# A change to a kernel

A Trainium2 kernel in raw Bass. Each change is traced through the code before it is run; then its result is given, and at the end why.

## The inputs

From the reference program:

~~~python
kernel_name = 'mk_seq_preln_d1_jaxref_r4_0ed402'
~~~

The reference program's inputs, by name, type and shape:

~~~text
L0_attn_x: float32 [4, 1024, 256]
L0_attn_Wq: float32 [256, 256]
L0_attn_bq: float32 [256]
L0_attn_Wk: float32 [256, 256]
L0_attn_bk: float32 [256]
L0_attn_Wv: float32 [256, 256]
L0_attn_bv: float32 [256]
L0_attn_Wo: float32 [256, 256]
L0_attn_bo: float32 [256]
L0_ffn_norm_weight: float32 [256]
L0_ffn_gate_weight: bfloat16 [8, 256]
L0_ffn_gate_bias: bfloat16 [8]
L0_ffn_mlp1_weight: bfloat16 [8, 512, 256]
L0_ffn_mlp1_bias: bfloat16 [8, 512]
L0_ffn_mlp2_weight: bfloat16 [8, 256, 256]
L0_ffn_mlp2_bias: bfloat16 [8, 256]
~~~

## The kernel

This version passes the check below. Parts that the changes do not touch are left out, as marked.

~~~python
# ... lines 1 to 3 stand in the diff
FP32 = mybir.dt.float32
FP32R = mybir.dt.float32r
BF16 = mybir.dt.bfloat16
INT32 = mybir.dt.int32
ALU = mybir.AluOpType
ACT = mybir.ActivationFunctionType
AX_X = mybir.AxisListType.X
P = 128
B, L, E = 4, 1024, 256
H, HD = 16, 16
NE, TOPK, FI = 8, 2, 256
LIMIT, ALPHA, EPS = 7.0, 1.702, 1e-5
CT = E // P
TT = L // P
HG = 4
NG = H // HG
KT = L // P
STEPS = NG * KT
# ... lines 22 to 27 stand in the diff
BLOCKS = 2 * FI // P
SROWS = 6 * HD
MROWS = 2
VW = HD + 1
# ... lines 32 to 34 left out
def looped(value):
    return not isinstance(value, int)
def block_kernel(nc, x, wqk, bqk, wv, bv, wo, bo, nw, gate, gate_b, w1, b1r, w2, b2, rope, ident_in, heads_in, rank_in, tri_in, lanes_in, ones_in,
                 out, safe_score=SAFE_SCORE):
# ... lines 39 to 49 stand in the diff
    def place(table, half, *stages):
        table.setdefault(divmod(half, 2), []).extend(stages)
    for st in ("x_in", "stats1", "rstd1", "xn"):
        place(PREP, AT[st], (st, 0))
    for a in range(2):
        place(PREP, AT[f"xT{a}"], ("xT", a))
        place(PREP, AT[f"v{a}"], ("v", a))
    for a in range(4):
        h = AT[f"qk{a}"]
        place(PREP, h, ("qk", a))
        for st in ("rope", "part1", "length", "part2", "part3"):
            place(PREP, h + AT[st], (st, a))
# ... lines 62 to 84 stand in the diff
    for i in range(4 * NCH + 2):
        tile = [(j % 4, j // 4) for j in (i, i - 1, i - 2)]
        if i < 4 * NCH:
            HEAD += [("qk", *tile[0])]
        if i >= 2:
            HEAD += [("length", *tile[2]), ("part2", *tile[2]), ("part3", *tile[2])]
# ... lines 91 to 100 left out
        if i == 3:
            HEAD += [("xT", 0, 1), ("xT", 1, 1)]
        if 1 <= i <= 4 * NCH:
            HEAD += [("part1", *tile[1])]
        if i < 4 * NCH:
# ... lines 106 to 112 stand in the diff
    LATE_FILLS = sum(st in FILLS for at, l in EXPERTS.items() for st, _ in l if at[0] >= STEPS)
    class Beside:
        def at(self, base, b, n, prep, post):
            self.n, self.last = base, None
            if looped(base) or base:
                for step in range(STEPS):
                    for half in range(2):
                        for _ in self.stages(b, n, step, half, prep, post, False):
                            pass
                self.n = base
        def stages(self, b, n, step, place, prep, post, late):
            todo = []
            after, before, before2 = (b + 1, n), ((b, n - 1) if n else (b - 1, NCH - 1)), (b - 1, n)
            if late:
                todo += [(st, a, before2) for st, a in EXPERTS.get((step + STEPS, place), [])]
            if prep:
                todo += [(st, a, after) for st, a in PREP.get((step, place), [])]
            if post:
                todo += [(st, a, before) for st, a in POST.get((step, place), [])]
                todo += [(st, a, before) for st, a in EXPERTS.get((step, place), [])]
            for st, a, (batch, chunk) in todo:
                k = (self.n, self.last, False)
                if st in FILLS:
                    self.n, self.last = self.n + 1, (st, a, NCH * batch + chunk)
                elif st == "down" and not alone(NCH * batch + chunk):
                    self.last = (st, a, NCH * batch + chunk)
                yield st, a, batch, chunk, k
        def head(self):
            made = []
            for st, a, n in HEAD:
                k = (self.n, made[-HEAD_BANKS] if len(made) >= HEAD_BANKS else None, True)
                if st in FILLS:
                    made.append((st, a, n))
                    self.n, self.last = self.n + 1, made[-1]
                yield st, a, 0, n, k
    ctx = ExitStack()
    with ctx:
        def sb(name, shape, dt):
            return ctx.enter_context(nc.sbuf_tensor(name, shape, dt))
        def ps(name, shape, dt):
            return ctx.enter_context(nc.psum_tensor(name, shape, dt))
        def sem(name):
            return ctx.enter_context(nc.semaphore(name))
# ... lines 156 to 159 left out
        xs = [scratch(f"xs{n}", (SLOTS, E), BF16) for n in range(NCH)]
        ys = [scratch(f"ys{n}", (SLOTS, E), FP32) for n in range(NCH)]
        w2f = scratch("w2f", (NE, P, CT * E), FP32)
# ... lines 163 to 172 left out
        b1_sb = sb("b1_sb", [NE + 1, BLOCKS * P], BF16)
# ... lines 174 to 180 left out
        rank = sb("rank", [P, NE], FP32)
# ... lines 182 to 194 left out
        V = sb("V", [P, KT, H, VW], FP32)
# ... lines 196 to 207 left out
        nf = sb("nf", [P, TC, E], BF16)
        x2b = sb("x2b", [P, TC, E], BF16)
        nfT = sb("nfT", [P, CT, C], BF16)
        acc = sb("acc", [P, TC, E], FP32)
# ... lines 212 to 223 stand in the diff
        st1, st2 = sb("st1", [P, TC, 6], FP32), sb("st2", [P, TC, 6], FP32)
        mv1, mv2 = sb("mv1", [P, TC, 2], FP32), sb("mv2", [P, TC, 2], FP32)
        var1, rstd1, var2, rstd2, ss, ms, rrms, top1, top2, pickm, dtop, etop, w_1, w_2 = (
            sb(n, [P, TC], FP32) for n in ("var1", "rstd1", "var2", "rstd2", "ss", "ms", "rrms", "top1", "top2",
                                           "pickm", "dtop", "etop", "w_1", "w_2"))
# ... lines 229 to 237 left out
        chosen, slot2 = (sb(n, [P, TOPK, TC, NE], FP32) for n in ("chosen", "slot2"))
        sel = sb("sel", [P, TC, NE], BF16)
        rk = sb("rk", [P, (TC + 1) * NE], FP32)
        over = sb("over", [P, NE, TC], FP32)
# ... lines 242 to 248 stand in the diff
        wsel = sb("wsel", [P, 2, TOPK, TC], FP32)
        S = ps("S", [P, 2, 2 * C], FP32)
        OP = ps("OP", [P, C], FP32)
        U = ps("U", [P, 2, C], FP32)
        D = ps("D", [P, C], FP32)
        c_ld, c_late, c_set, c_set2, passed = (sem(n) for n in ("c_ld", "c_late", "c_set", "c_set2", "passed"))
        d_full = sem("d_full")
        x_ld, stat1, aggr1, var1_s, rstd1_s, xn_s, xnT_s = (
            sem(n) for n in ("x_ld", "stat1", "aggr1", "var1_s", "rstd1_s", "xn_s", "xnT_s"))
        qk_b, qk_sw, qk_cos, qk_sin, qk_rot, qk_p1, qk_sq, qk_r1, qk_p2, qk_p3 = (
            sem(n) for n in ("qk_b", "qk_sw", "qk_cos", "qk_sin", "qk_rot", "qk_p1", "qk_sq", "qk_r1", "qk_p2", "qk_p3"))
        scr_w = [sem("scr_w0"), sem("scr_w1")]
        nrm_red, nsq_s, nsqa_s, bound_s, flag_s = (sem(n) for n in ("nrm_red", "nsq_s", "nsqa_s", "bound_s", "flag_s"))
        vn_s, v_s = sem("vn_s"), sem("v_s")
        ex_ld = [sem("ex_ld0"), sem("ex_ld1")]
        ex_mm, ex_red, ex_t, m_set, m_w, m_zero = (sem(n) for n in ("ex_mm", "ex_red", "ex_t", "m_set", "m_w", "m_zero"))
        st_ld = [sem("st_ld0"), sem("st_ld1")]
        s_done, exp_done, av_done = sem("s_done"), sem("exp_done"), sem("av_done")
        o_ev, ot_s, rec_s, half_s, on_s = (sem(n) for n in ("o_ev", "ot_s", "rec_s", "half_s", "on_s"))
        x1_ld, x1_b, x1_s, stat2, aggr2, var2_s, rstd2_s, xc_s, ss_s, ms_s, rrms_s, nf_s, nfT_s = (
            sem(n) for n in ("x1_ld", "x1_b", "x1_s", "stat2", "aggr2", "var2_s", "rstd2_s", "xc_s", "ss_s", "ms_s",
                             "rrms_s", "nf_s", "nfT_s"))
# ... lines 271 to 278 stand in the diff
        N_LOADS, N_LATE = 6, 13
        N_CONST_SET2 = 10
        STACK = 16 * (2 * len(PRODUCTS) + 1)
        EX_STACK = 16 * 2 * len(PRODUCTS)
        GATES1 = 14
        RANKED, PLACED, TILED = GATES1 + 1, GATES1 + 10, GATES1 + 15
# ... lines 285 to 291 stand in the diff
            k, _, ahead = filling
            return (D[:, :], U[:, 0, :], U[:, 1, :], OP[:, :])[k % HEAD_BANKS] if ahead else D[:, :]
        def in_head(u):
            return not looped(u) and u < NCH
        def alone(u):
            return not looped(u) and u == B * NCH - 1
        def pair_banks(u, m):
            if alone(u):
                return ((U[:, :, :], S[:, 0, :].rearrange("p (q t) -> p q t", q=2))[m % 2],
                        S[:, 1, C * (m % 2):C * (m % 2 + 1)])
            return U[:, :, :], D[:, :]
# ... lines 303 to 309 stand in the diff
            for signal, value in waits:
                engine.wait_ge(signal, value)
                engine.sem_inc(passed, 1)
# ... lines 313 to 317 left out
        def run(engine, beside, stage, attend, start, turn):
            beside.at(0, 0, 0, False, False)
            for now in beside.head():
                stage(*now)
            start()
            turn(0)
            def body(b, prep, base):
                beside.at(base, b - 1, NCH - 1, True, looped(b) or b >= 1)
                for n in range(NCH):
                    w = NCH * b + n
                    for s in range(STEPS):
                        def aside(place):
                            for now in beside.stages(b, n, s, place, prep, looped(b) or w >= 1, looped(b) or w >= 2):
                                stage(*now)
                        attend(b, n, s, prep, aside)
                if prep:
                    turn(b + 1)
            body(0, True, FILLED0)
            with engine.Fori(1, B - 1) as b:
                body(b, True, FILLED1 + LOOP_FILLS * (b - 1))
            body(B - 1, False, FILLED3)
            beside.at(FILLED4, B - 1, NCH - 1, False, True)
            for step in range(FINAL + 1):
                for place in range(2):
                    attend(B, 0, step, False, None, place)
                    left = (B, 0, step, place, False, True, True) if step < STEPS else (B, 1, step - STEPS, place, False, False, True)
                    for now in beside.stages(*left):
                        stage(*now)
        block = ctx.enter_context(nc.Block())
        @block.sync
        def _(sp):
# ... lines 349 to 378 left out
            def stage(st, a, bb, n, filling):
                k, bank = filling[0], bank_of(filling)
# ... lines 381 to 385 left out
                elif st == "x_in":
                    if looped(u) or u >= 1:
                        sp.wait_ge(xn_s, TC * u)
                    sp.dma_start(X[:, :, :], x_v[bass.ds(u, 1)].rearrange("o p t c -> (o p) t c")).then_inc(x_ld, 16)
                elif st == "part3":
                    sp.wait_ge(qk_p3, 4 * u + a + 1)
                    ch = slice(P * (a % 2), P * (a % 2 + 1))
                    to = q_scr[bb, n, :, ch, :] if a < 2 else k_scr[bb, :, ch, C * n:C * (n + 1)]
                    sp.dma_start(to.rearrange("a p t -> p a t"), parts[:, a % 2, :, :]).then_inc(scr_w[a % 2], 16)
                elif st == "x1_in":
# ... lines 396 to 419 stand in the diff
                    sp.dma_start(ys[n][2 * P * a:2 * P * a + P * nt, :].rearrange("(q p) c -> p q c", p=P),
                                 ysb[:, a % 2, 0:E * nt].rearrange("p (q c) -> p q c", c=E)).then_inc(y_w[a % 2], 16)
                elif st == "final":
                    sp.wait_ge(x2_s, 2 * (u + 1))
                    sp.dma_start(out_v[bass.ds(u, 1)].rearrange("o p t c -> (o p) t c"), acc[:, :, :]).then_inc(out_w, 16)
            def attend(b, n, s, prep, aside, place=None):
                g, kt = divmod(s, KT)
# ... lines 427 to 434 stand in the diff
                    done = 2 * KT * (NG * (NCH * b + n) + g + 1)
                    if g < 2 or n == 0:
                        sp.wait_ge(s_done, done)
                        stack(b, n if g < 2 else n + 1, (g + 2) % NG, st_ld[g % 2], True)
                    elif prep:
                        wait_apart(sp, (s_done, done), (scr_w[0], 64 * (b + 2)), (scr_w[1], 64 * (b + 2)), (flag_s, b + 2))
# ... lines 441 to 469 left out
            run(sp, Beside(), stage, attend, lambda: None, turn)
            sp.wait_ge(out_w, 16 * B * NCH)
        @block.tensor
        def _(pe):
            mm = nc.tensor.matmul
# ... lines 475 to 481 stand in the diff
                u = NCH * bb + n
                if st in FILLS and filling[1]:
# ... lines 484 to 488 left out
                elif st == "xT":
                    pe.wait_ge(xn_s, TC * (u + 1))
                    for t in range(TC):
                        last = nc.tensor.transpose(bank[:, P * t:P * (t + 1)], xn[:, t, P * a:P * (a + 1)], ident[:, :])
                    last.then_inc(d_full, 1)
                elif st == "qk":
                    pe.wait_ge(xnT_s, 2 * (u + 1))
                    for c in range(CT):
                        last = mm(bank[:, :], wqk_sb[:, c, P * a:P * (a + 1)], xnT[:, c, :], start=c == 0, stop=c == CT - 1)
                    last.then_inc(d_full, 1)
                elif st == "length":
                    pe.wait_ge(qk_sq, 4 * u + a + 1)
                    mm(bank[:, :], same_head[:, :], sq[:, :], start=True, stop=True).then_inc(d_full, 1)
                elif st == "v":
                    for t in range(2):
                        for c in range(CT):
                            last = mm(bank[:, E * t:E * (t + 1)], xnT[:, c, P * (2 * a + t):P * (2 * a + t + 1)], wv_sb[:, c, :],
                                      start=c == 0, stop=c == CT - 1)
                    last.then_inc(d_full, 1)
                elif st == "wo":
                    pe.wait_ge(on_s, 2 * (u + 1))
                    for t in range(2):
                        tok = P * (2 * a + t)
                        for c in range(CT):
                            last = mm(bank[:, E * t:E * (t + 1)], Op[:, c, tok:tok + P], wo_sb[:, c, :],
                                      start=c == 0, stop=c == CT - 1)
                    last.then_inc(d_full, 1)
                elif st == "nfT":
                    pe.wait_ge(nf_s, TC * (u + 1))
                    for c in range(CT):
                        for t in range(TC):
                            last = nc.tensor.transpose(bank[:, :].bitcast(BF16)[:, C * c + P * t:C * c + P * (t + 1)],
                                                       nf[:, t, P * c:P * (c + 1)], identb[:, :])
                    last.then_inc(d_full, 1)
                elif st == "logits":
                    pe.wait_ge(nfT_s, u + 1)
                    for t in range(TC):
                        for c in range(CT):
                            last = mm(bank[:, NE * t:NE * (t + 1)], nfT[:, c, P * t:P * (t + 1)], gate_sb[:, c, :],
                                      start=c == 0, stop=c == CT - 1)
                    last.then_inc(d_full, 1)
                elif st == "rank":
                    pe.wait_ge(gating, GATING * u + GATES1)
                    each, width = sel[:, :, :].rearrange("p t e -> p (t e)"), TC * NE
                    mm(bank[:, 0:width], tri[:, :], each, start=True, stop=False)
                    for d in range(1, TC):
                        mm(bank[:, NE * d:width], ones[:, :], each[:, 0:width - NE * d], start=False, stop=d == TC - 1)
# ... lines 536 to 541 stand in the diff
                        last = nc.tensor.transpose(bank[0:NE, P * t:P * (t + 1)], comb[:, t, :], ident[:, :])
                    last.then_inc(d_full, 1)
                elif st == "b2":
                    pe.wait_ge(combT_s, u + 1)
                    for t in range(2):
                        tok = P * (2 * a + t)
# ... lines 548 to 558 stand in the diff
                    expert_up(a, u)
                elif st == "down":
                    if not alone(u):
                        pe.wait_ge(*read_of(*filling[1]))
                    expert_down(a, u)
# ... lines 564 to 591 stand in the diff
                for q in range(tiles_of(m)):
                    for k in range(4):
                        it, part = k // 2, (act_hi, act_lo)[k % 2]
                        r = FI * q + P * it
                        last = mm(bank[:, E * q:E * (q + 1)], part[:, m % 2, r:r + P], W2[:, 2 * (m % 2) + q, E * it:E * (it + 1)],
                                  start=k == 0, stop=k == 3)
                last.then_inc(m2_mm, 1)
            def scores(b, n, s, j2):
# ... lines 600 to 605 left out
                for i in range(2):
                    j = 2 * j2 + i
                    last = mm(S[:, j2, C * i:C * (i + 1)], Ks[0:SROWS + MROWS, g % 2, j, P * kt:P * (kt + 1)],
                              Qs[0:SROWS + MROWS, g % 2, j, :], start=True, stop=True)
                last.then_inc(s_done, 1)
            def values(b, n, s):
# ... lines 612 to 618 left out
                for j in range(HG):
                    last = mm(OP[32 * j:32 * j + VW, :], V[:, kt, HG * g + j, :], probs[:, s % 2, C * j:C * (j + 1)],
                              start=kt == 0, stop=kt == KT - 1)
                last.then_inc(av_done, 1)
            def attend(b, n, s, prep, aside, place=None):
# ... lines 624 to 633 left out
            def turn(b):
                wait_apart(pe, (flag_s, b + 1))
                flag = pe.value_load(exact_flag[0:1, bass.ds(b, 1)], min_val=0, max_val=1)
                with pe.If(flag > 0):
                    if not (isinstance(b, int) and b == 0):
                        wait_apart(pe, (exp_done, NCH * PAIRS * b))
                    for n in range(NCH):
                        for g in range(NG):
                            wait_apart(pe, (ex_ld[g % 2], EX_STACK * (4 * b + 2 * n + g // 2 + 1)))
                            for j in range(HG):
                                for t in range(TC):
# ... lines 645 to 647 left out
                                    for hf in range(2):
                                        last = mm(S[:, i % 2, C * hf:C * (hf + 1)], Qs[0:SROWS, g % 2, j, P * t:P * (t + 1)],
# ... lines 650 to 652 left out
                    for t in range(TT):
                        last = nc.tensor.transpose(S[0:H, 0, P * t:P * (t + 1)], mx[:, t, :], ident[:, :])
# ... lines 655 to 664 left out
        def _(act):
            def stage(st, a, bb, n, filling):
                k, bank = filling[0], bank_of(filling)
# ... lines 668 to 726 left out
            def attend(b, n, s, prep, aside, place=None):
# ... lines 728 to 736 left out
                if after:
                    exps(*after, 0)
                aside(0)
# ... lines 740 to 750 stand in the diff
            tt = nc.gpsimd.tensor_tensor
            def stage(st, a, bb, n, filling):
                k, bank = filling[0], bank_of(filling)
# ... lines 754 to 759 left out
                elif st == "rope":
                    cols, q = slice(C * n, C * (n + 1)), a % 2
                    if not in_head(u):
# ... lines 763 to 765 left out
                        tt(rot[:, q, :], qb[:, q, :], cos_sb[:, cols], ALU.mult).then_inc(qk_cos, 1)
                    pool.wait_ge(qk_sw, 4 * u + a + 1)
                    tt(sw[:, q, :], sw[:, q, :], sin_sb[:, cols], ALU.mult).then_inc(qk_sin, 1)
                    if not in_head(u):
                        pool.wait_ge(qk_cos, 4 * u + a + 1)
                        pool.wait_ge(qk_sin, 4 * u + a + 1)
                        tt(rot[:, q, :], rot[:, q, :], sw[:, q, :], ALU.add).then_inc(qk_rot, 1)
# ... lines 773 to 775 left out
                elif st == "guard" and n == NCH - 1:
                    wait_apart(pool, (nsq_s, bb + 1))
                    nc.gpsimd.partition_all_reduce(nsqa[:, :], nsq2[:, :], P, bass.bass_isa.ReduceOp.max).then_inc(nsqa_s, 1)
                elif st == "x1_b":
                    wait_apart(pool, (x1_ld, 16 * (u + 1)))
                    tt(X1s[:, n, :, :], X1s[:, n, :, :], bo_sb[:, None, :].to_broadcast([P, TC, E]), ALU.add).then_inc(x1_b, 1)
# ... lines 782 to 784 left out
                elif st == "rrms":
                    pool.wait_ge(ms_s, u + 1)
                    tt(rrms[:, :], ms[:, :], half_pow[:, :], ALU.pow).then_inc(rrms_s, 1)
                elif st == "lo":
                    i, w = NPAIR * u + a, FI * tiles_of(a)
                    if looped(u) or u or a >= 2:
                        pool.wait_ge(m2_mm, i - 1)
# ... lines 792 to 826 stand in the diff
            def norm_stats(src, st, mv, var, stat_s, aggr_s, var_s, u):
                for t in range(TC):
                    v.bn_stats(st[:, t, :], src[:, t, :]).then_inc(stat_s, 1)
# ... lines 830 to 833 left out
                v.tensor_scalar(var[:, :], mv[:, :, 1], EPS, None, ALU.add).then_inc(var_s, 1)
            def stage(st, a, bb, n, filling):
                k, bank = filling[0], bank_of(filling)
# ... lines 837 to 841 left out
                elif st == "weights":
# ... lines 843 to 847 left out
                    v.memset(oneh[:, :], 1.0).then_inc(c_set2, 1)
# ... lines 849 to 913 left out
                elif st == "ms":
                    dve.wait_ge(ss_s, TC * (u + 1))
                    v.tensor_scalar(ms[:, :], ss[:, :], 1.0 / E, EPS, ALU.mult, ALU.add).then_inc(ms_s, 1)
                elif st == "nf":
                    dve.wait_ge(rrms_s, u + 1)
                    if looped(u) or u:
                        dve.wait_ge(sc_s, 16 * TOPK * TC * u)
                    for t in range(TC):
                        v.scalar_tensor_tensor(nf[:, t, :], xc[:, n, t, :], rrms[:, t:t + 1], nw_sb[:, :],
                                               ALU.mult, ALU.mult).then_inc(nf_s, 1)
                elif st == "logits":
                    dve.wait_ge(d_full, k + 1)
                    v.tensor_tensor(lgb[:, :, :], bank[:, 0:TC * NE].rearrange("p (t e) -> p t e", e=NE),
                                    gate_b_sb[:, None, :].to_broadcast([P, TC, NE]), ALU.add).then_inc(gating, 1)
                elif st == "gates1":
                    gates1(u)
                elif st == "rank":
                    dve.wait_ge(d_full, k + 1)
                    place_slots(u, n, bank)
                elif st == "gates2":
                    gates2(u, n)
                elif st == "gx":
                    w = P * CT * tiles_of(a)
                    dve.wait_ge(d_full, k + 1)
# ... lines 938 to 945 stand in the diff
                elif st == "b2":
                    dve.wait_ge(d_full, k + 1)
                    if looped(u) or u:
                        dve.wait_ge(out_w, 16 * u)
                    v.tensor_copy(acc[:, 2 * a:2 * a + 2, :].rearrange("p t c -> p (t c)"), bank[:, :]).then_inc(acc_s, 1)
# ... lines 951 to 954 left out
            def chain(u, k):
                done = [k]
                def link(ins):
                    done[0] += 1
                    ins.then_inc(gating, 1)
                    dve.wait_ge(gating, GATING * u + done[0])
                    return done[0]
# ... lines 962 to 964 left out
            def gates1(u):
                link = chain(u, 1)
# ... lines 967 to 980 left out
            def place_slots(u, n, bank):
                link = chain(u, GATES1)
# ... lines 983 to 993 left out
                link(v.reduce_sum(pos_f[:, :], slot2[:, :, :, :].rearrange("p k t e -> p (k t) e"), AX_X))
                assert link(v.tensor_copy(pos[:, n, :], pos_f[:, :])) == PLACED
                order, lane = lanes[:, TC:TC + 2 * NPAIR], lanes[0:NE, TC + 2 * NPAIR:TC + 2 * NPAIR + 1]
                link(v.tensor_tensor(past[:, :, :], end[:, None, NE:2 * NE].to_broadcast([P, 2 * NPAIR, NE]),
                                     order[:, :, None].to_broadcast([P, 2 * NPAIR, NE]), ALU.is_le))
# ... lines 999 to 1005 stand in the diff
                dve.wait_ge(etop_s, u + 1)
                link(v.tensor_scalar(w_2[:, :], etop[:, :], 1.0, None, ALU.add))
                link(v.reciprocal(w_1[:, :], w_2[:, :]))
                link(v.tensor_tensor(w_2[:, :], w_1[:, :], etop[:, :], ALU.mult))
                link(v.tensor_scalar(wsel[:, n, 0, :], w_1[:, :], 0.5, None, ALU.mult))
                link(v.tensor_scalar(wsel[:, n, 1, :], w_2[:, :], 0.5, None, ALU.mult))
# ... lines 1012 to 1027 stand in the diff
                bank, output = pair_banks(u, m)
                if st == "up":
# ... lines 1030 to 1041 stand in the diff
                        dve.wait_ge(y_w[q], rows_in(u, m) - 16)
                    v.tensor_copy(ysb[:, q, 0:w], output[:, 0:w]).then_inc(y_s, 1)
                if st == "hidden":
                    dve.wait_ge(th_s, i + 1)
# ... lines 1046 to 1052 stand in the diff
                        if looped(u) or u or m >= 2:
                            dve.wait_ge(m2_mm, i - 1)
                        v.tensor_copy(act_hi[:, q, 0:w], l_sb[:, q, 0:w]).then_inc(hi_s, 1)
            def final(u, n):
                accv, x1v = (t[:, :, :].rearrange("p t c -> p (t c)") for t in (acc, X1s[:, n]))
                cb, xcv = (t[:, :, :].rearrange("p t c -> p (t c)") for t in (x2b, xc[:, n]))
                dve.wait_ge(comb2_s, TOPK * TC * (u + 1))
                v.tensor_copy(cb, accv).then_inc(cb_s, 1)
                dve.wait_ge(cb_s, u + 1)
                v.tensor_tensor(cb, cb, xcv, ALU.add).then_inc(fo_s, 1)
                dve.wait_ge(fo_s, u + 1)
                for hf in range(2):
                    r = slice(C * hf, C * (hf + 1))
                    v.tensor_tensor(accv[:, r], x1v[:, r], cb[:, r], ALU.add).then_inc(x2_s, 1)
# ... lines 1067 to 1083 left out
            def attend(b, n, s, prep, aside, place=None):
# ... lines 1085 to 1115 left out
def layouts(np, d):
    f = lambda n: np.asarray(d[n])
    wq, wk, wv, wo = (f(f"L0_attn_W{n}") for n in "qkvo")
    by_channel = lambda w: w.reshape(NG, HG, HD, -1).transpose(0, 2, 1, 3).reshape(E, -1)
    wq, wk, bq, bk = (by_channel(w) for w in (wq, wk, f("L0_attn_bq"), f("L0_attn_bk")))
    w1 = f("L0_ffn_mlp1_weight").reshape(NE, CT, P, 2, CT, P)
    w2 = f("L0_ffn_mlp2_weight").reshape(NE, E, CT, P)
# ... lines 1123 to 1141 left out
def constants(np):
# ... lines 1143 to 1148 left out
    return {
# ... lines 1150 to 1154 left out
        "lanes_in": np.concatenate([np.tile(P * np.arange(TC), (P, 1)), np.tile(np.arange(2 * NPAIR), (P, 1)), p[:, None]],
                                   axis=1).astype(np.float32),
# ... lines 1157 to 1171 left out
~~~

## The check

Each version is built for the chip and then run in the instruction-level simulator with its race detector on. The run must end, and the outputs must be finite and agree with the reference within bounds. A version can fail by a data race, a semaphore race, a deadlock, NaN or inf, wrong values, a read of memory that it has not written, or a refusal by the build. The simulator fills memory that was never written with NaN and refuses most reads of bytes that still belong to an earlier tile.

## Change 1, to the kernel above

~~~diff
--- before.py
+++ after.py
@@ -1,3 +1,4 @@
+import math
 from contextlib import ExitStack
 import concourse.bass as bass
 from concourse import mybir
@@ -22,6 +23,7 @@
 C = 512
 NCH = L // C
 TC = C // P
+SWISH_LIMIT = LIMIT * (1.0 + math.tanh(ALPHA * LIMIT / 2))
 NT = C * TOPK // P + NE - 1
 NPAIR = (NT + 1) // 2
 SLOTS = NT * P
@@ -39,11 +41,11 @@
     AT = {"x_in": 0, "stats1": 1, "rstd1": 1, "xn": 4, "xT0": 7, "xT1": 8, "qk0": 10, "qk1": 12, "qk2": 22,
           "qk3": 30, "rope": 2, "part1": 3, "length": 5, "part2": 7, "part3": 10, "v0": 37, "v1": 42, "guard":
           1, "flag": 8, "x1_in": 0, "x1_b": 7, "wo0": 13, "wo1": 14, "stats2": 15, "rstd2": 16, "xc": 17, "ss":
-          18, "ms": 18, "rrms": 20, "nf": 22, "nfT": 24, "logits": 26, "gates1": 26, "etop": 27, "rank": 30, "gates2": 30, "scatter": 33,
+          18, "ms": 18, "rrms": 20, "nf": 22, "nfT": 24, "logits": 26, "gates1": 26, "etop": 27, "rank": 30, "gates2": 30, "bias": 32,
           "combT": 34}
-    FFN0, PACE = 40, 6
-    WL, XG, TANH, HIDDEN, LO, DOWN, STORE = -4, -3, 3, 4, 5, 8, 9
-    UP = 2
+    SCATTER = 33
+    FFN0, PACE = 46, 6
+    W1L, XG, W2L, UP, TANH, HIDDEN, LO, DOWN, STORE = -8, -6, -2, 2, 3, 4, 5, 8, 9
     PREP = {}
     POST = {}
     EXPERTS = {}
@@ -62,23 +64,26 @@
     place(PREP, h + AT["length"] + AT["guard"], ("guard", 0))
     place(PREP, h + AT["length"] + AT["guard"] + AT["flag"], ("flag", 0))
     for st in ("x1_in", "x1_b", "stats2", "rstd2", "xc", "ss", "ms", "rrms", "nf", "nfT", "logits", "gates1", "etop",
-               "rank", "gates2", "scatter", "combT"):
+               "rank", "gates2", "bias", "combT"):
         place(POST, AT[st], (st, 0))
     for a in range(2):
         place(POST, AT[f"wo{a}"], ("wo", a))
+    for t in range(TC):
+        place(POST, SCATTER + t, ("scatter", t))
     for m in range(NPAIR):
         h = FFN0 + PACE * m
-        for st, off in (("wl", WL), ("xg", XG), ("gx", 0), ("up", UP), ("tanh", TANH), ("hidden", HIDDEN), ("lo", LO),
+        for st, off in (("w1l", W1L), ("xg", XG), ("w2l", W2L), ("gx", 0), ("up", UP), ("tanh", TANH), ("hidden", HIDDEN), ("lo", LO),
                         ("down", DOWN), ("store", STORE)):
             place(EXPERTS, h + off, (st, m))
     h = FFN0 + PACE * (NPAIR - 1) + DOWN
     for a in range(2):
         place(EXPERTS, h - 4 + 2 * a, ("b2", a))
-    place(EXPERTS, h + 2, ("gather", 0))
-    place(EXPERTS, h + 6, ("combine", 0))
-    place(EXPERTS, h + 7, ("final", 0))
-    FINAL = (h + 7) // 2
-    ORDER = ("gx", "up", "down", "tanh", "hidden", "lo", "store", "wl", "xg", "b2", "gather", "combine", "final")
+    for t in range(TC):
+        place(EXPERTS, h + 2 + t // 2 * 4 + t % 2, ("gather", t))
+        place(EXPERTS, h + 5 + t // 2 * 4 + t % 2, ("combine", t))
+    place(EXPERTS, h + 11, ("final", 0))
+    FINAL = (h + 11) // 2
+    ORDER = ("gx", "up", "down", "tanh", "hidden", "lo", "store", "w2l", "w1l", "xg", "b2", "gather", "combine", "final")
     for l in EXPERTS.values():
         l.sort(key=lambda e: (ORDER.index(e[0]), e[1]))
     HEAD = [("stats1", 0, 0), ("rstd1", 0, 0), ("xn", 0, 0), ("x_in", 0, 1), ("early", 0, 0), ("xT", 0, 0), ("xT", 1, 0)]
@@ -106,7 +111,7 @@
             HEAD += [("sum", *tile[0])]
     HEAD += [("guard", 0, 1), ("flag", 0, 1)]
     HEAD_BANKS = 4
-    FILLS = ("xT", "qk", "v", "length", "wo", "nfT", "logits", "rank", "combT", "b2", "gx")
+    FILLS = ("xT", "qk", "v", "length", "wo", "nfT", "logits", "rank", "bias", "combT", "b2", "gx")
     PREP_FILLS = sum(st in FILLS for l in PREP.values() for st, _ in l)
     POST_FILLS = sum(st in FILLS for l in POST.values() for st, _ in l)
     EARLY_FILLS = sum(st in FILLS for at, l in EXPERTS.items() for st, _ in l if at[0] < STEPS)
@@ -212,12 +217,13 @@
         combT = sb("combT", [NE, C], FP32)
         W1 = sb("W1", [P, 4, CT, BLOCKS * P], BF16)
         W2 = sb("W2", [P, 4, CT * E], FP32R)
-        xg = sb("xg", [P, 2, 2, E], BF16)
+        xg = sb("xg", [P, 4, 2, E], BF16)
         xgT = sb("xgT", [P, 2, 2 * CT * P], BF16)
         act_hi = sb("act_hi", [P, 2, C], FP32R)
         act_lo = sb("act_lo", [P, 2, C], FP32R)
         ysb = sb("ysb", [P, 2, C], FP32)
-        yg = sb("yg", [P, TC, TOPK, E], FP32)
+        yg = sb("yg", [P, 2, TOPK, E], FP32)
+        bT = sb("bT", [P, BLOCKS, 2 * NPAIR], FP32)
         g_sb = sb("g_sb", [P, 2, C], FP32)
         l_sb = sb("l_sb", [P, 2, C], FP32)
         th_sb = sb("th_sb", [P, 2, C], FP32)
@@ -242,7 +248,7 @@
         ends = [sb(f"ends{i}", [P, 2 * NE], FP32) for i in range(4)]
         past = sb("past", [P, 2 * NPAIR, NE], FP32)
         eid_f, eid_m = (sb(n, [P, 2 * NPAIR], FP32) for n in ("eid_f", "eid_m"))
-        eid = sb("eid", [P, 2 * NPAIR], INT32)
+        eid = sb("eid", [P, 2, 2 * NPAIR], INT32)
         oneh = sb("oneh", [NE + 1, 2 * NPAIR], BF16)
         pos_f = sb("pos_f", [P, TOPK * TC], FP32)
         pos = sb("pos", [P, 2, TOPK * TC], INT32)
@@ -271,8 +277,9 @@
         gating, dtop_s, etop_s, comb_s, combT_s, acc_s = (
             sem(n) for n in ("gating", "dtop_s", "etop_s", "comb_s", "combT_s", "acc_s"))
         w2_ld, w2_s, w2_w, xs_z, sc_s = (sem(n) for n in ("w2_ld", "w2_s", "w2_w", "xs_z", "sc_s"))
-        w_ld, xg_ld, y_w = ([sem(f"{n}{i}") for i in range(2)] for n in ("w_ld", "xg_ld", "y_w"))
-        yg_ld = [sem(f"yg_ld{t}") for t in range(TC)]
+        w1_ld, w2_in, y_w, yg_ld = ([sem(f"{n}{i}") for i in range(2)] for n in ("w1_ld", "w2_in", "y_w", "yg_ld"))
+        xg_ld = [sem(f"xg_ld{i}") for i in range(4)]
+        bT_s, lb_s = sem("bT_s"), sem("lb_s")
         xgT_s, m1_mm, g_s, l_s, th_s, t1_s, act_s, hi_s, lo_s, m2_mm, y_s, comb2_s = (
             sem(n) for n in ("xgT_s", "m1_mm", "g_s", "l_s", "th_s", "t1_s", "act_s", "hi_s", "lo_s", "m2_mm", "y_s", "comb2_s"))
         cb_s, fo_s, x2_s, out_w = sem("cb_s"), sem("fo_s"), sem("x2_s"), sem("out_w")
@@ -285,7 +292,7 @@
         GATING = TILED + 7
         PAIRS = 2 * STEPS
         same_head_f, tri_f = O[:, 0, 0:P], O[:, 1, 0:P]
-        w2_all = yg[:, :, :, :].rearrange("p t k c -> p (t k c)").bitcast(BF16).rearrange("p (e n) -> p e n", e=NE)
+        w2_all = yg[:, :, :, :].rearrange("p t k c -> p (t k c)").bitcast(BF16).rearrange("p (e n) -> p e n", e=4)
         x_v = x.rearrange("b (n t p) c -> (b n) p t c", p=P, t=TC)
         out_v = out.rearrange("b (n t p) c -> (b n) p t c", p=P, t=TC)
         def bank_of(filling):
@@ -303,7 +310,7 @@
         def tiles_of(m):
             return min(2, NT - 2 * m)
         def weights_in(u, m):
-            return 16 * (sum(2 * tiles_of(i) for i in range(m % 2, NPAIR, 2)) * u + sum(2 * tiles_of(i) for i in range(m % 2, m + 1, 2)))
+            return 16 * (sum(tiles_of(i) for i in range(m % 2, NPAIR, 2)) * u + sum(tiles_of(i) for i in range(m % 2, m + 1, 2)))
         def rows_in(u, m):
             return 16 * (NPAIR // 2 * u + m // 2 + 1)
         def wait_apart(engine, *waits):
@@ -396,24 +403,30 @@
                     if looped(bb) or bb:
                         sp.wait_ge(x2_s, 2 * (u - 1))
                     sp.dma_start(X1s[:, n, :, :], x_v[bass.ds(u, 1)].rearrange("o p t c -> (o p) t c")).then_inc(x1_ld, 16)
-                elif st == "wl":
-                    wait_apart(sp, (gating, GATING * u + TILED))
-                    if not looped(u) and u == 0 and a == 0:
-                        wait_apart(sp, (w2_w, 32))
-                    if looped(u) or u or a >= 2:
-                        wait_apart(sp, (m2_mm, NPAIR * u + a - 1))
+                elif st in ("w1l", "w2l"):
+                    if st == "w1l":
+                        wait_apart(sp, (gating, GATING * u + TILED))
+                        if looped(u) or u or a >= 2:
+                            wait_apart(sp, (m1_mm, NPAIR * u + a - 1))
+                    else:
+                        if not looped(u) and u == 0 and a == 0:
+                            wait_apart(sp, (w2_w, 32))
+                        if looped(u) or u or a >= 2:
+                            wait_apart(sp, (m2_mm, NPAIR * u + a - 1))
                     for q in range(tiles_of(a)):
                         t, to = 2 * a + q, 2 * (a % 2) + q
-                        e = sp.value_load(eid[0:1, t:t + 1], min_val=0, max_val=NE - 1)
-                        sp.dma_start(W1[:, to, :, :], w1[bass.ds(e, 1)].rearrange("o p c n -> (o p) c n")).then_inc(w_ld[a % 2], 16)
-                        sp.dma_start(W2[:, to, :].bitcast(FP32), w2f[bass.ds(e, 1)].rearrange("o p n -> (o p) n")).then_inc(w_ld[a % 2], 16)
+                        e = sp.value_load(eid[0:1, n, t:t + 1], min_val=0, max_val=NE - 1)
+                        if st == "w1l":
+                            sp.dma_start(W1[:, to, :, :], w1[bass.ds(e, 1)].rearrange("o p c n -> (o p) c n")).then_inc(w1_ld[a % 2], 16)
+                        else:
+                            sp.dma_start(W2[:, to, :].bitcast(FP32), w2f[bass.ds(e, 1)].rearrange("o p n -> (o p) n")).then_inc(w2_in[a % 2], 16)
                 elif st == "xg":
-                    sp.wait_ge(sc_s, 16 * TOPK * TC * (u + 1))
-                    if looped(u) or u or a >= 2:
-                        sp.wait_ge(xgT_s, NPAIR * u + a - 1)
+                    wait_apart(sp, (sc_s, 16 * TOPK * TC * (u + 1)))
+                    if looped(u) or u or a >= 4:
+                        wait_apart(sp, (xgT_s, NPAIR * u + a - 3))
                     nt = tiles_of(a)
-                    sp.dma_start(xg[:, a % 2, 0:nt, :], xs[n][2 * P * a:2 * P * a + P * nt, :].rearrange("(q p) c -> p q c", p=P)
-                                 ).then_inc(xg_ld[a % 2], 16)
+                    sp.dma_start(xg[:, a % 4, 0:nt, :], xs[n][2 * P * a:2 * P * a + P * nt, :].rearrange("(q p) c -> p q c", p=P)
+                                 ).then_inc(xg_ld[a % 4], 16)
                 elif st == "store":
                     sp.wait_ge(y_s, NPAIR * u + a + 1)
                     nt = tiles_of(a)
@@ -427,8 +440,8 @@
                 if aside is not None:
                     aside(0)
                     aside(1)
-                if isinstance(b, int) and b == 0 and n == 0 and s in (1, 3):
-                    i = s // 2
+                if isinstance(b, int) and b == 0 and n == 0 and s in (1, 7):
+                    i = s // 4
                     sp.wait_ge(w2_s, i + 1)
                     sp.dma_start(w2f[4 * i:4 * (i + 1)].rearrange("e p n -> p e n"), W2[:, :, :].bitcast(FP32)).then_inc(w2_w, 16)
                 if aside is not None and kt == KT - 1:
@@ -475,7 +488,7 @@
             def read_of(st, a, u):
                 return {"xT": (xnT_s, 2 * u + a + 1), "qk": (qk_b, 4 * u + a + 1), "length": (nrm_red, 4 * u + a + 1),
                         "v": (vn_s, 2 * u + a + 1), "wo": (x1_s, 2 * u + a + 1), "nfT": (nfT_s, u + 1),
-                        "down": (y_s, NPAIR * u + a + 1), "rank": (gating, GATING * u + RANKED), "gx": (xgT_s, NPAIR * u + a + 1),
+                        "down": (y_s, NPAIR * u + a + 1), "rank": (gating, GATING * u + RANKED), "gx": (xgT_s, NPAIR * u + a + 1), "bias": (bT_s, u + 1),
                         "logits": (gating, GATING * u + 1), "combT": (combT_s, u + 1), "b2": (acc_s, 2 * u + a + 1)}[st]
             def stage(st, a, bb, n, filling):
                 k, bank = filling[0], bank_of(filling)
@@ -536,6 +549,11 @@
                     for t in range(TC):
                         last = mm(bank[:, width:width + NE], ones[:, :], each[:, NE * t:NE * (t + 1)], start=t == 0, stop=t == TC - 1)
                     last.then_inc(d_full, 1)
+                elif st == "bias":
+                    pe.wait_ge(gating, GATING * u + TILED)
+                    for k in range(BLOCKS):
+                        last = mm(bank[:, 2 * NPAIR * k:2 * NPAIR * (k + 1)], b1_sb[:, P * k:P * (k + 1)], oneh[:, :], start=True, stop=True)
+                    last.then_inc(d_full, 1)
                 elif st == "combT":
                     pe.wait_ge(comb_s, u + 1)
                     for t in range(TC):
@@ -548,11 +566,11 @@
                         last = mm(bank[:, E * t:E * (t + 1)], combT[:, tok:tok + P], b2f[:, :], start=True, stop=True)
                     last.then_inc(d_full, 1)
                 elif st == "gx":
-                    pe.wait_ge(xg_ld[a % 2], rows_in(u, a))
+                    pe.wait_ge(xg_ld[a % 4], 16 * (NPAIR // 4 * u + a // 4 + 1))
                     for q in range(tiles_of(a)):
                         for c in range(CT):
                             i = CT * q + c
-                            last = nc.tensor.transpose(bank[:, :].bitcast(BF16)[:, P * i:P * (i + 1)], xg[:, a % 2, q, P * c:P * (c + 1)],
+                            last = nc.tensor.transpose(bank[:, :].bitcast(BF16)[:, P * i:P * (i + 1)], xg[:, a % 4, q, P * c:P * (c + 1)],
                                                        identb[:, :])
                     last.then_inc(d_full, 1)
                 elif st == "up":
@@ -564,28 +582,28 @@
             def expert_up(m, u):
                 i = NPAIR * u + m
                 pe.wait_ge(xgT_s, i + 1)
-                pe.wait_ge(w_ld[m % 2], weights_in(u, m))
+                pe.wait_ge(w1_ld[m % 2], weights_in(u, m))
                 if alone(u) and m == 0:
                     pe.wait_ge(exp_done, PAIRS * B * NCH)
                 if alone(u) and m >= 2:
-                    pe.wait_ge(l_s, i - 1)
+                    pe.wait_ge(lb_s, i - 1)
                 elif not alone(u) and (looped(u) or u or m):
-                    pe.wait_ge(l_s, i)
+                    pe.wait_ge(lb_s, i)
                 elif m == 0:
-                    pe.wait_ge(l_s, i)
+                    pe.wait_ge(lb_s, i)
                 bank, _ = pair_banks(u, m)
                 for q in range(tiles_of(m)):
                     for k in range(BLOCKS):
                         cols = slice(P * k, P * (k + 1))
-                        mm(bank[:, q, cols], b1_sb[:, cols], oneh[:, 2 * m + q:2 * m + q + 1].to_broadcast([NE + 1, P]), start=True, stop=False)
                         for c in range(CT):
                             r = P * (CT * q + c)
                             last = mm(bank[:, q, cols], W1[:, 2 * (m % 2) + q, c, cols], xgT[:, m % 2, r:r + P],
-                                      start=False, stop=c == CT - 1)
+                                      start=c == 0, stop=c == CT - 1)
                 last.then_inc(m1_mm, 1)
             def expert_down(m, u):
                 i = NPAIR * u + m
                 pe.wait_ge(lo_s, i + 1)
+                pe.wait_ge(w2_in[m % 2], weights_in(u, m))
                 if alone(u) and m >= 2:
                     pe.wait_ge(y_s, i - 1)
                 _, bank = pair_banks(u, m)
@@ -740,11 +758,14 @@
                 if after:
                     exps(*after, 1)
                 aside(1)
+                if isinstance(b, int) and b == 0 and n == 0 and s == 0:
+                    act.wait_ge(w2_s, 1)
+                    act.dma_start(w2_all, w2[4:8].rearrange("e p i c -> p e (i c)")).then_inc(w2_ld, 16)
                 if isinstance(b, int) and b == 0 and n == 0 and s == 4:
                     for i in range(NCH):
                         act.dma_start(xs[i], w1[4 * i:4 * (i + 1)].rearrange("e p c (h n) -> (e p c h) n", n=E)[0:SLOTS]).then_inc(xs_z, 16)
             act.wait_ge(c_ld, 16 * N_LOADS)
-            act.dma_start(w2_all, w2.rearrange("e p i c -> p e (i c)")).then_inc(w2_ld, 16)
+            act.dma_start(w2_all, w2[0:4].rearrange("e p i c -> p e (i c)")).then_inc(w2_ld, 16)
             run(act, Beside(), stage, attend, lambda: None, lambda b: None)
         @block.gpsimd
         def _(pool):
@@ -792,35 +813,40 @@
                     pool.wait_ge(hi_s, i + 1)
                     tt(act_lo[:, a % 2, 0:w], l_sb[:, a % 2, 0:w], act_hi[:, a % 2, 0:w].bitcast(FP32), ALU.subtract).then_inc(lo_s, 1)
                 elif st == "scatter":
-                    wait_apart(pool, (gating, GATING * u + PLACED), (nf_s, TC * (u + 1)))
-                    if not looped(u) and u < NCH:
-                        wait_apart(pool, (xs_z, 16 * NCH))
+                    if a == 0:
+                        wait_apart(pool, (gating, GATING * u + PLACED), (nf_s, TC * (u + 1)))
+                        if not looped(u) and u < NCH:
+                            wait_apart(pool, (xs_z, 16 * NCH))
                     for k in range(TOPK):
-                        for t in range(TC):
-                            i = TC * k + t
-                            nc.gpsimd.indirect_dma_start(xs[n], bass.IndirectOffsetOnAxis(ap=pos[:, n, i:i + 1], axis=0),
-                                                         nf[:, t, :], None).then_inc(sc_s, 16)
+                        i = TC * k + a
+                        nc.gpsimd.indirect_dma_start(xs[n], bass.IndirectOffsetOnAxis(ap=pos[:, n, i:i + 1], axis=0),
+                                                     nf[:, a, :], None).then_inc(sc_s, 16)
                 elif st == "gather":
-                    wait_apart(pool, *((y_w[i], rows_in(u, NPAIR - 1)) for i in range(2)))
-                    for t in range(TC):
-                        for k in range(TOPK):
-                            i = TC * k + t
-                            nc.gpsimd.indirect_dma_start(yg[:, t, k, :], None, ys[n],
-                                                         bass.IndirectOffsetOnAxis(ap=pos[:, n, i:i + 1], axis=0)).then_inc(yg_ld[t], 16)
-            def upper_weights():
+                    if a == 0:
+                        wait_apart(pool, *((y_w[i], rows_in(u, NPAIR - 1)) for i in range(2)))
+                    if a >= 2:
+                        wait_apart(pool, (comb2_s, TOPK * (TC * u + a - 1)))
+                    for k in range(TOPK):
+                        i = TC * k + a
+                        nc.gpsimd.indirect_dma_start(yg[:, a % 2, k, :], None, ys[n],
+                                                     bass.IndirectOffsetOnAxis(ap=pos[:, n, i:i + 1], axis=0)).then_inc(yg_ld[a % 2], 16)
+            def upper_weights(i):
+                pool.wait_ge(w2_ld, 16 * (i + 1))
+                if i:
+                    pool.wait_ge(w2_w, 16)
+                nc.gpsimd.tensor_scalar(W2[:, :, :], w2_all, 1.0, 1.0, ALU.mult, ALU.mult).then_inc(w2_s, 1)
+            def start():
                 pool.wait_ge(c_late, 16 * N_LATE)
-                pool.wait_ge(w2_ld, 16)
-                for i in range(2):
-                    if i:
-                        pool.wait_ge(w2_w, 16)
-                    nc.gpsimd.tensor_scalar(W2[:, :, :], w2_all[:, 4 * i:4 * (i + 1), :], 1.0, 1.0, ALU.mult, ALU.mult).then_inc(w2_s, 1)
+                upper_weights(0)
             def attend(b, n, s, prep, aside, place=None):
                 g, kt = divmod(s, KT)
+                if isinstance(b, int) and b == 0 and n == 0 and s == 6:
+                    upper_weights(1)
                 if aside is not None:
                     aside(0)
                     aside(1)
             pool.wait_ge(c_set, 1)
-            run(pool, Beside(), stage, attend, upper_weights, lambda b: None)
+            run(pool, Beside(), stage, attend, start, lambda b: None)
         @block.vector
         def _(dve):
             v = nc.vector
@@ -938,8 +964,11 @@
                     if looped(u) or u or a >= 2:
                         dve.wait_ge(m1_mm, NPAIR * u + a - 1)
                     v.tensor_copy(xgT[:, a % 2, 0:w], bank[:, :].bitcast(BF16)[:, 0:w]).then_inc(xgT_s, 1)
+                elif st == "bias":
+                    dve.wait_ge(d_full, k + 1)
+                    v.tensor_copy(bT[:, :, :].rearrange("p k t -> p (k t)"), bank[:, 0:BLOCKS * 2 * NPAIR]).then_inc(bT_s, 1)
                 elif st == "combine":
-                    combine(u, n)
+                    combine(a, u, n)
                 elif st == "combT":
                     dve.wait_ge(d_full, k + 1)
                     v.tensor_copy(combT[:, :], bank[0:NE, :]).then_inc(combT_s, 1)
@@ -999,7 +1028,7 @@
                 link(v.reduce_sum(eid_f[:, :], past[:, :, :], AX_X))
                 link(v.tensor_scalar(eid_m[:, :], eid_f[:, :], float(NE - 1), None, ALU.min))
                 link(v.tensor_scalar(oneh[0:NE, :], eid_m[0:NE, :], lane, None, ALU.is_equal))
-                assert link(v.tensor_copy(eid[:, :], eid_m[:, :])) == TILED
+                assert link(v.tensor_copy(eid[:, n, :], eid_m[:, :])) == TILED
             def gates2(u, n):
                 oh1, oh2 = chosen[:, 0], chosen[:, 1]
                 link = chain(u, TILED)
@@ -1012,16 +1041,16 @@
                 link(v.tensor_tensor(oh1[:, :, :], oh1[:, :, :], over_experts(w_1), ALU.mult))
                 assert link(v.tensor_tensor(oh2[:, :, :], oh2[:, :, :], over_experts(w_2), ALU.mult)) == GATING
                 v.tensor_tensor(comb[:, :, :], oh1[:, :, :], oh2[:, :, :], ALU.add).then_inc(comb_s, 1)
-            def combine(u, n):
-                dve.wait_ge(acc_s, 2 * (u + 1))
+            def combine(t, u, n):
+                if t == 0:
+                    dve.wait_ge(acc_s, 2 * (u + 1))
+                dve.wait_ge(yg_ld[t % 2], 16 * TOPK * (TC // 2 * u + t // 2 + 1))
                 for k in range(TOPK):
-                    for t in range(TC):
-                        if k == 0:
-                            dve.wait_ge(yg_ld[t], 16 * TOPK * (u + 1))
-                        else:
-                            dve.wait_ge(comb2_s, TOPK * TC * u + t + 1)
-                        v.scalar_tensor_tensor(acc[:, t, :], yg[:, t, k, :], wsel[:, n, k, t:t + 1], acc[:, t, :],
-                                               ALU.mult, ALU.add).then_inc(comb2_s, 1)
+                    done = TOPK * (TC * u + t) + k
+                    if k:
+                        dve.wait_ge(comb2_s, done)
+                    v.scalar_tensor_tensor(acc[:, t, :], yg[:, t % 2, k, :], wsel[:, n, k, t:t + 1], acc[:, t, :],
+                                           ALU.mult, ALU.add).then_inc(comb2_s, 1)
             def expert(st, m, u):
                 q, i, nt = m % 2, NPAIR * u + m, tiles_of(m)
                 w = FI * nt
@@ -1030,12 +1059,15 @@
                     dve.wait_ge(m1_mm, i + 1)
                     if looped(u) or u or m >= 2:
                         dve.wait_ge(act_s, i - 1)
-                    v.tensor_scalar(g_sb[:, q, 0:w].rearrange("p (q t) -> p q t", t=FI), bank[:, 0:nt, 0:FI], LIMIT, None,
-                                    ALU.min).then_inc(g_s, 1)
-                    if looped(u) or u or m >= 2:
-                        dve.wait_ge(lo_s, i - 1)
-                    v.tensor_scalar(l_sb[:, q, 0:w].rearrange("p (q t) -> p q t", t=FI), bank[:, 0:nt, FI:2 * FI], 1.0 - LIMIT, None,
-                                    ALU.max).then_inc(l_s, 1)
+                    for gl, to, done in ((0, g_sb, g_s), (1, l_sb, lb_s)):
+                        if gl and (looped(u) or u or m >= 2):
+                            dve.wait_ge(lo_s, i - 1)
+                        v.tensor_tensor(to[:, q, 0:w].rearrange("p (q k t) -> p q k t", q=nt, k=2),
+                                        bank[:, 0:nt, FI * gl:FI * (gl + 1)].rearrange("p q (k t) -> p q k t", k=2),
+                                        bT[:, 2 * gl:2 * gl + 2, 2 * m:2 * m + nt].rearrange("p k q -> p q k")[:, :, :, None]
+                                        .to_broadcast([P, nt, 2, P]), ALU.add).then_inc(done, 1)
+                    dve.wait_ge(lb_s, i + 1)
+                    v.tensor_scalar(l_sb[:, q, 0:w], l_sb[:, q, 0:w], 1.0 - LIMIT, 1.0 + LIMIT, ALU.max, ALU.min).then_inc(l_s, 1)
                 if st == "down":
                     dve.wait_ge(m2_mm, i + 1)
                     if looped(u) or u or m >= 2:
@@ -1046,7 +1078,7 @@
                     v.scalar_tensor_tensor(th_sb[:, q, 0:w], th_sb[:, q, 0:w], 1.0, g_sb[:, q, 0:w], ALU.add, ALU.mult).then_inc(t1_s, 1)
                     dve.wait_ge(t1_s, i + 1)
                     dve.wait_ge(l_s, i + 1)
-                    v.scalar_tensor_tensor(l_sb[:, q, 0:w], l_sb[:, q, 0:w], 1.0 + LIMIT, th_sb[:, q, 0:w],
+                    v.scalar_tensor_tensor(l_sb[:, q, 0:w], th_sb[:, q, 0:w], SWISH_LIMIT, l_sb[:, q, 0:w],
                                            ALU.min, ALU.mult).then_inc(act_s, 1)
                     if not alone(u):
                         dve.wait_ge(act_s, i + 1)
~~~

### Trace

**Step 1, hunks in order.**
- `SWISH_LIMIT` is a new constant, from `math`.
- The schedule gains `bias` at half 32. `scatter`, `gather` and `combine` are split per t. `wl` is split into `w1l` and `w2l`. `FFN0` becomes 46, and `FILLS` gains `bias`.
- `xg` has 4 slots and `yg` 2; `bT` is new; `eid` has 2 copies.
- Semaphores: `w1_ld`, `w2_in`, `xg_ld` by 4, `yg_ld` by 2, `bT_s`, `lb_s`.
- `w2_all` holds 4 experts; the conversion of w2 runs in two halves on ACT, Pool and SP.
- PE: the bias matmul leaves `expert_up` and gets its own fill of D. `expert_down` waits `w2_in`.
- DVE: `up` adds `bT`, the clamp of l becomes two-sided, the gate's clamp moves after the swish, and `combine` runs per t.

**Step 2, space and shapes.** `xg` grows 2048 B per partition, `yg` shrinks 4096, `bT` adds 256 and `eid` 64, so the total falls. `w2_all` is 2*2*256 fp32 = 2048 bf16, cut by e=4 into 512 = `CT * E`, which matches `W2[:, :, :]`.

**Step 3, w2 in two halves.** ACT loads 0:4 (`w2_ld` 16). Pool's `start` waits 16, writes W2, `w2_s` 1. ACT at s=0 waits `w2_s` 1 before overwriting `w2_all`, so Pool's read is over. SP at s=1 stores W2 to w2f (`w2_w` 16). Pool at s=6 waits `w2_ld` 32 and `w2_w` 16, then rewrites W2. SP at s=7 waits `w2_s` 2 and stores 4:8. Could this form a cycle? Every wait points to an earlier step of another queue, and SP reaches s=1 without needing Pool's s=6. It closes. The first `w2l` waits `w2_w` 32, and later ones follow it on SP.

**Step 4, W1 and W2 slots.** NT=15 and NPAIR=8, so even pairs give 8 tiles and odd pairs 7. `weights_in(0,0)`=32, `weights_in(0,7)`=16*7=112, `weights_in(1,1)`=16*9=144. One DMA per tile on each semaphore matches. `w1l` for a waits `m1_mm` 8u+a-1, which is pair a-2 of the same slot, including a=0 at u=1 (count 7, through pair 6). `w2l` does the same with `m2_mm`. So two loads of one semaphore never overlap beyond a pair, and that pair is waited for in full.

**Step 5, order on SP.** `w1l(a)` sits at 38+6a, `xg(a)` at 40+6a, `w2l(a)` at 44+6a. `w2l(a)` needs down of a-2 at 42+6a, and `w1l(a+1)` needs up of a-1 at 42+6a. Neither needs a later SP action; `w2l(a-2)` feeds down of a-2 and is long issued. No deadlock appears.

**Step 6, eid.** Is `eid[:, n]` rewritten while SP still reads it? The reads for u end at half 86, that is half 22 two chunks on; the rewrite of the same n is a whole chunk later. The order is carried by value_load, then the W2 DMA, `w2_in`, `m2_mm`, and DVE's `dve.wait_ge(m2_mm, i + 1)`, ahead of that rewrite on DVE. `w2l` has no gating wait, but `w1l` of the same pair, earlier on SP, has it.

**Step 7, the bias fill.** PE waits `gating` TILED, past both the write of `oneh` and that of eid. Four matmuls write columns 0:64 of D, each a whole group on disjoint columns. The Trainium skill's PSUM page says that first_mm clears bits and keeps data, so they coexist. The loop reuses the name `k`, but PE does not read it afterwards in that branch. `b1_sb` is read earlier than before; Pool's `start` waits `c_late` 208, and later chunks' rope work passes from Pool toward PE long before w=1.

**Step 8, bT.** DVE writes `bT` and later reads it in `up` with no direct wait on `bT_s`. The Trainium skill's Vector page warns that a same-engine read-after-write is not safe by order alone. Between them stands the combT fill: PE waits `read_of` of the previous fill, which is `(bT_s, u + 1)`, then raises `d_full`, and DVE waits that in `combT`. This closes it. The rewrite for u+1 falls at half 32; the last read, up of pair 7 at 90, is half 26, and DVE waits `lb_s` after it. `oneh` is rewritten only after DVE has waited on the bias fill's `d_full`.

**Step 9, fill counts.** `POST_FILLS` counts `bias` by itself, and `read_of` has its entry. Both PE and DVE walk the same `todo`. Fills of D keep waiting for the previous reader.

**Step 10, the up stage.** Operands: output and bank as p,q,k,t, and `bT` with steps 1, 16 and 0 for q,k,t, so three free dimensions, matching the 3-D patterns named for tensor_tensor. One input is PSUM, one SBUF. Block 2*gl+k matches `FI * gl + P * k`. The in-place clamp waits `lb_s` i+1. PE's reuse of U waits `lb_s`, raised by the last bank reader. g_sb waits `act_s` i-1, l_sb `lo_s` i-1, as needed.

**Step 11, the arithmetic.** Is clamping after the swish equal? th becomes (1+tanh(αg/2))·g, increasing for positive g and negative for negative g, so min with 7(1+tanh(α·7/2)) equals clamping g at 7. l is clamped to [-6, 8], now whole before the product. The `hidden` stage waits `t1_s` and `l_s`.

**Step 12, xg.** Slots a%4; the reuse waits `xgT_s` 8u+a-3, the copy of pair a-4. `gx` waits 16*(2u+a//4+1): pair 7 of u=0 gives 32, pair 3 of u=1 gives 48. Counts agree. The scatter's total is still 16*8 per u.

**Step 13, gather and combine.** Slot t%2 takes four DMAs per u. `combine` waits 32*(2u+t//2+1): t=2, u=0 gives 64. Gather a=2 waits `comb2_s` 2*(4u+1), after combine of t=0. For a=0 at u=1 the old reads of t=2 are covered by `y_w`, whose stores follow DVE's `y_s`, after `final` waited `comb2_s` 8u. k=1 waits 8u+2t+1, just the k=0 result. Halves: gather 98, 99, 102, 103; combine 101, 102, 105, 106; final 107, so FINAL=53, key (53,1), reached by the last loop as step 21 of (B,1).

**Step 14, weighing.** No fault was found. The riskiest new access is DVE's read of `bT` in `up`, closed by the combT fill's `read_of` wait together with `dve.wait_ge(d_full, k + 1)`. Some head and load lines are left out and keep a residue of doubt. The forecast is a pass.

Verdict before the run: it passes the check (chance of passing: 84 in 100).

### Result

The version passed the check. It also gave the right result on a Trainium2 chip.

## Why change 1 passed

A near version failed with a data race:

~~~text
RaceCondition: Single-core race (core 0)
WRITE(eid) without proper synchronization with prior op READ(eid) which is SP_sequencer instruction #399, but this WRITE is only synchronized with SP_sequencer instructions through #396.
Prior Instruction I-1064 :  SP TensorLoad out=[R[SP_tmp_load_eid_1063]] in=[dt.int32@eid_set+14:[[16, 1], [1, 1]]] 
Current Instruction I-16289 : DVE TensorCopy wait:S[gating]>=R[DVE_tmp_16286] out=[dt.int32@eid_set:[[16, 128], [1, 16]]] in=[dt.float32@eid_m_set:[[16, 128], [1, 16]]]  update:S[gating]++1
~~~

From that version to this one:

~~~diff
--- before.py
+++ after.py
@@ -249,5 +249,5 @@
         past = sb("past", [P, 2 * NPAIR, NE], FP32)
         eid_f, eid_m = (sb(n, [P, 2 * NPAIR], FP32) for n in ("eid_f", "eid_m"))
-        eid = sb("eid", [P, 2 * NPAIR], INT32)
+        eid = sb("eid", [P, 2, 2 * NPAIR], INT32)
         oneh = sb("oneh", [NE + 1, 2 * NPAIR], BF16)
         pos_f = sb("pos_f", [P, TOPK * TC], FP32)
@@ -416,5 +416,5 @@
                     for q in range(tiles_of(a)):
                         t, to = 2 * a + q, 2 * (a % 2) + q
-                        e = sp.value_load(eid[0:1, t:t + 1], min_val=0, max_val=NE - 1)
+                        e = sp.value_load(eid[0:1, n, t:t + 1], min_val=0, max_val=NE - 1)
                         if st == "w1l":
                             sp.dma_start(W1[:, to, :, :], w1[bass.ds(e, 1)].rearrange("o p c n -> (o p) c n")).then_inc(w1_ld[a % 2], 16)
@@ -1029,5 +1029,5 @@
                 link(v.tensor_scalar(eid_m[:, :], eid_f[:, :], float(NE - 1), None, ALU.min))
                 link(v.tensor_scalar(oneh[0:NE, :], eid_m[0:NE, :], lane, None, ALU.is_equal))
-                assert link(v.tensor_copy(eid[:, :], eid_m[:, :])) == TILED
+                assert link(v.tensor_copy(eid[:, n, :], eid_m[:, :])) == TILED
             def gates2(u, n):
                 oh1, oh2 = chosen[:, 0], chosen[:, 1]
~~~

The tightest place is `eid`. A chunk's `w2l` load for pair 7 falls at half 46+42-2 = 86, which is half 22 two chunks on. The next chunk's `rank`, whose `place_slots` rewrites `eid`, falls at half 30 of that same pass. The earliest printed proof that the load is done runs through its W2 DMA, `w2_in`, the down matmul and DVE's `dve.wait_ge(m2_mm, i + 1)`, at half 96, that is half 32: after the rewrite.

The near version kept one copy, and the message shows it: an SP TensorLoad at `eid_set+14` (tile 14, so pair 7) against DVE's TensorCopy to `eid_set`. The message does not say which stage loaded it; likely `w2l`, since the `w1l` load of pair 7 is already covered by `w1_ld`, `m1_mm` and DVE's up stage at half 90, i.e. 26.

Here `eid[:, n, :]` and `eid[0:1, n, t:t + 1]` alternate copies, so the same copy is rewritten a whole chunk later, after that `m2_mm` wait. The rule, from the message and the code: a write must be ordered after every earlier read of its bytes, sequencer register loads included.

The trace in hindsight. Step 6 decided it: reads end at half 86, or 22, the same copy is rewritten "a whole chunk later", and the chain through `m2_mm` covers the `w2l` load; it does not spell out that one copy would race, and step 14 ranks `bT` as riskier. Recounted and right: 112 and 144 in step 4, 32 and 48 in step 12, FINAL 53 in step 13. Step 7 rests on left-out lines for where `b1_sb` is loaded and on an asserted rope order; the passing run finds no race there, and the chip result was right.

To carry over. When one load stage is split so that a later half reads an index table again, find the wait that proves that last register load done and check that it comes before the table's next rewrite, or that the rewrite goes to another copy.
